# A change to a kernel

A Trainium2 kernel in raw Bass. Each change is traced through the code before it is run; then its result is given, and at the end why.

## The inputs

From the reference program:

~~~python
kernel_name = 'mk_flamingo_gated_d2_seqx_r8_1c8099'
~~~

The reference program's inputs, by name, type and shape:

~~~text
x: float32 [8, 128, 128]
ctx_1024: float32 [8, 128, 128]
mask_BxS2_bf0: bool [8, 128]
g_xattn: float32 [2]
g_ffn: float32 [2]
L0_xattn_Wq: float32 [128, 1024]
L0_xattn_Wk: float32 [128, 1024]
L0_xattn_Wv: float32 [128, 1024]
L0_xattn_Wo: float32 [1024, 128]
L0_xattn_bo: float32 [128]
L0_ffn_gate_w: float32 [12, 128]
L0_ffn_expert_bias: float32 [12]
L0_ffn_w1: float32 [8, 256, 128]
L0_ffn_w2: float32 [8, 128, 256]
L1_xattn_Wq: float32 [128, 128]
L1_xattn_bq: float32 [128]
L1_xattn_Wk: float32 [128, 128]
L1_xattn_bk: float32 [128]
L1_xattn_Wv: float32 [128, 128]
L1_xattn_bv: float32 [128]
L1_xattn_Wo: float32 [128, 128]
L1_xattn_bo: float32 [128]
L1_ffn_router_w: float32 [128, 8]
L1_ffn_router_b: float32 [8]
L1_ffn_routed_w1: float32 [8, 128, 64]
L1_ffn_routed_w3: float32 [8, 128, 64]
L1_ffn_routed_w2: float32 [8, 64, 128]
L1_ffn_shared_w1: float32 [2, 128, 64]
L1_ffn_shared_w3: float32 [2, 128, 64]
L1_ffn_shared_w2: float32 [2, 64, 128]
~~~

## The kernel

This version passes the check below. Parts that the changes do not touch are left out, as marked.

~~~python
from contextlib import ExitStack
import concourse.bass as bass
from concourse import mybir
F32 = mybir.dt.float32
F32R = mybir.dt.float32r
BF16 = mybir.dt.bfloat16
U8 = mybir.dt.uint8
ALU = mybir.AluOpType
ACT = mybir.ActivationFunctionType
X = mybir.AxisListType.X
P = 128
B = 8
T = B * P
HALF = T // 2
HB = B // 2
H4 = 4
G = 4
DH0 = 64
SCALE0 = DH0 ** -0.5
DH1 = 8
SCALE1 = DH1 ** -0.5
GR = H4 * DH1
E0, E0F, F0 = 12, 8, 256
E1, E1S = 8, 10
F1 = 64
C0 = F0 // P
C1 = E1S * F1 // P
MASKED = -float(2 ** 100)
EPS = 1e-5
N0 = 6
N1 = 2
def build(nc, x, ctxT, mask, g_x, g_f, w0, wo0, bo0, gw0, gb0, f0w1, f0w2,
          wqk1, bqk1, wv1, bv1, wo1, bo1, gw1, gb1, f1w13, f1w2,
          ident, causal, lo_row, head_row, rev0, rev1, out):
    with ExitStack() as ctx:
        def sb(name, shape, dt=F32):
            return ctx.enter_context(nc.sbuf_tensor(name, shape, dt))
        def sem(name):
            return ctx.enter_context(nc.semaphore(name))
# ... lines 40 to 67 left out
        w_raw = sb("w_raw", [P, 768])
        w_hi = sb("w_hi", [P, 768], F32R)
        w_lo = sb("w_lo", [P, 768], F32R)
        wo_st = sb("wo_st", [P, 2, 2, P])
        wo1_st = sb("wo1_st", [P, P])
        b_raw = sb("b_raw", [P, 2])
        bscale = sb("bscale", [P, 2])
# ... lines 75 to 93 left out
        oT = sb("oT", [P, 2, HALF])
# ... lines 95 to 100 left out
        gateT = sb("gateT", [E0, HALF])
        gbc = [sb(f"gbc{h}", [P, E0F, HALF]) for h in range(2)]
        hid = sb("hid", [P, 2, C0, HALF])
        y_g = sb("y_g", [P, 2, HALF])
        gate_dram = nc.dram_tensor("gate_dram", (4, E0, HALF), F32, kind="Internal").ap()
        bank = [ctx.enter_context(nc.psum_tensor(f"bank{i}", [P, 512], F32)) for i in range(8)]
        S_BANK, T_BANK, M_BANK, O_BANK, L_BANK = bank[0:2], bank[2:4], bank[4:6], bank[6], bank[7]
        def heads(b):
            return b[:, :].rearrange("p (h k) -> p h k", h=H4)
        def half(h):
            return slice(HALF * h, HALF * (h + 1))
        def seqs(h):
            return slice(HB * h, HB * (h + 1))
        in_x, in_ctx, in_w, in_mask, in_misc, in_f0, in_w1, in_f1 = (
            sem(n) for n in ("in_x", "in_ctx", "in_w", "in_mask", "in_misc", "in_f0", "in_w1", "in_f1"))
        consts, ctx_split, mask_done, tanh_done = (
            sem(n) for n in ("consts", "ctx_split", "mask_done", "tanh_done"))
        order = {e: [sem(f"{e}_order"), 0] for e in ("dve", "pool")}
        def link(eng, name, ins):
            c = order[name]
            c[1] += 1
            ins.then_inc(c[0], 1)
            eng.wait_ge(c[0], c[1])
        def named(prefix, names):
            return {n: sem(f"{prefix}_{n}") for n in names.split()}
        ln = [named(f"n{n}", "accT_t xz res stat rstd xn xnT_p xnT_hi xnT") for n in range(4)]
        at = [named(f"a{n}", "w_in w_split wo_in b_in b_split proj q_ready k_ready v_p v_ready "
                    "scores nmax exp rsum probs_n probsT_p probsT o_p oT y_p acc "
                    "q_free k_free q_hi k_hi k_s") for n in range(2)]
        ex = [named(f"f{n}", "w_in w_split wo_in h_p hid up y_p y_g acc "
                    "logit_p diff ediff gate gateT_p gateT gate_out gbc") for n in range(2)]
        fin_t, fin, stored = sem("fin_t"), sem("fin"), sem("stored")
        block = ctx.enter_context(nc.Block())
        @block.sync
        def _(sp):
            def spread(dst, src, n, s):
                sp.dma_start(dst, src.rearrange("(a t) -> a t", a=1).to_broadcast([P, n])).then_inc(s, 16)
            sp.dma_start(x_sb[:, seqs(0), :], x.rearrange("b t d -> t b d")[:, seqs(0), :]).then_inc(in_x, 16)
            sp.dma_start(ctx_f[:], ctxT).then_inc(in_ctx, 16)
            sp.dma_start(w_raw[:], w0[0]).then_inc(at[0]["w_in"], 16)
            sp.dma_start(id_sb[:], ident).then_inc(in_w, 16)
            spread(mask_u8[:], mask, T, in_mask)
# ... lines 143 to 151 left out
            def row(src, i):
                return src[i] if isinstance(i, int) else src[bass.ds(i, 1)].rearrange("a p n -> (a p) n")
            def attention_weights(n, w_src, width, wo_src, wo_dst, b_src=None):
                a = at[n]
                def step(s, i, ahead):
                    if ahead is not None:
                        sp.wait_ge(a["w_split"], 2 * s + 2)
                        sp.dma_start(w_raw[:, 0:width], row(w_src, ahead)).then_inc(a["w_in"], 16)
                        if b_src is not None:
                            sp.wait_ge(a["b_split"], s + 1)
                            sp.dma_start(b_raw[:], row(b_src, ahead)).then_inc(a["b_in"], 16)
                    if not (isinstance(s, int) and s == 0):
                        sp.wait_ge(a["y_p"], s)
                    sp.dma_start(wo_dst, row(wo_src, i)).then_inc(a["wo_in"], 16)
                step(0, 0, 1)
                with sp.Fori(1, G - 1) as i:
                    step(i, i, i + 1)
                step(G - 1, G - 1, 0)
                with sp.Fori(0, G - 1) as i:
                    step(i + G, i, i + 1)
                step(2 * G - 1, G - 1, None)
            def expert_weights(n, w_src, w2_src, w2_width, last_wo):
                f = ex[n]
                steps = w_src.shape[0]
                for u in range(2 * steps):
                    e, side = u % steps, u % 2
                    if u >= 2:
                        sp.wait_ge(f["w_split"], 2 * (u - 1))
                    if u:
                        sp.wait_ge(f["w_in"], 16 * u)
                    sp.dma_start(w_raw[:, 256 * side:256 * side + 256], w_src[e]).then_inc(f["w_in"], 16)
                    if u == 0:
                        sp.wait_ge(*last_wo)
                    if u >= 2:
                        sp.wait_ge(f["y_p"], u - 1)
                    if u:
                        sp.wait_ge(f["wo_in"], 16 * u)
                    sp.dma_start(wo_st[:, side].rearrange("p c n -> p (c n)")[:, 0:w2_width], w2_src[e]
                                 ).then_inc(f["wo_in"], 16)
            attention_weights(0, w0, 768, wo0, wo_st[:, 0].rearrange("p c n -> p (c n)"))
            sp.dma_start(wv1_sb[:], wv1).then_inc(in_w1, 16)
            spread(bv1_sb[:], bv1, P, in_w1)
            sp.dma_start(gw_sb[1][:], gw1).then_inc(in_f1, 16)
            spread(gb_sb[1][:], gb1, E1, in_f1)
            spread(rev_sb[1][:], rev1, E1, in_f1)
            sp.wait_ge(at[0]["w_split"], 4 * G)
            expert_weights(0, f0w1, f0w2, 256, (at[0]["y_p"], 2 * G))
            sp.wait_ge(ex[0]["w_split"], 4 * E0F)
            sp.dma_start(w_raw[:, 0:256], wqk1[0]).then_inc(at[1]["w_in"], 16)
            sp.dma_start(b_raw[:], bqk1[0]).then_inc(at[1]["b_in"], 16)
            attention_weights(1, wqk1, 256, wo1, wo1_st[0:GR, :], bqk1)
            sp.wait_ge(at[1]["w_split"], 4 * G)
            sp.wait_ge(ex[0]["y_p"], 2 * E0F)
            expert_weights(1, f1w13, f1w2, P, (ex[0]["y_p"], 2 * E0F))
            for h in range(2):
                sp.wait_ge(fin, h + 1)
                sp.dma_start(out.rearrange("b t d -> t b d")[:, seqs(h), :], xn[:, seqs(h), :]).then_inc(stored, 16)
            sp.wait_ge(stored, 32)
        @block.gpsimd
        def _(pool):
            g = nc.gpsimd
            for dst, value in ((neg_half[:], -0.5), (kpad[:], 0.0), (vpad[:], 0.0), (v1pad[:], 0.0),
                               (oT1[:], 0.0), (wo1_st[:], 0.0), (bscale[:, 0:1], SCALE1), (bscale[:, 1:2], 1.0)):
                g.memset(dst, value).then_inc(consts, 1)
            def split_lo(s, width, u, side=0):
                sl = slice(256 * side, 256 * side + width)
                pool.wait_ge(s["w_split"], 2 * u + 1)
                g.tensor_tensor(w_lo[:, sl], w_raw[:, sl], w_hi[:, sl].bitcast(F32), ALU.subtract
                                ).then_inc(s["w_split"], 1)
            def norm(n, h):
                s = ln[n]
                pool.wait_ge(s["stat"], h + 1)
                if n == h == 0:
                    pool.wait_ge(consts, 8)
                link(pool, "pool", g.tensor_scalar(var_eps[:, seqs(h)], mv[:, seqs(h), 1], EPS, None, ALU.add))
                g.tensor_tensor(rstd[:, seqs(h)], var_eps[:, seqs(h)], neg_half[:, seqs(h)], ALU.pow
                                ).then_inc(s["rstd"], 1)
            def zero_experts(h):
                pool.wait_ge(ex[0]["gate"], 2 * h + 2)
                g.tensor_tensor(xz[:, seqs(h), :], xn[:, seqs(h), :],
                                wzero[:, seqs(h)].unsqueeze(2).to_broadcast([P, HB, P]), ALU.mult
                                ).then_inc(ln[2]["xz"], 1)
            def normalise(a, s, t):
                pool.wait_ge(a["rsum"], HB * s + t + 1)
                if t >= 2:
                    pool.wait_ge(a["probsT_p"], HB * s + t - 1)
                g.tensor_tensor(probs_n[:, t % 2], probs[:, t % 2],
                                rsum[:, t % 2, :].unsqueeze(2).to_broadcast([P, H4, P]), ALU.mult
                                ).then_inc(a["probs_n"], 1)
            def main(n, s, ahead, layer=None):
                for t in range(HB):
                    normalise(at[n], s, t)
                    if t == 1 and layer:
                        norm(*layer)
                    if t == 2 and ahead:
                        split_lo(at[n], 768 if n == 0 else 256, s + 1)
            def attention(n, layers):
                split_lo(at[n], 768 if n == 0 else 256, 0)
                for h in range(2):
                    main(n, G * h, True, layers[h])
                    main(n, G * h + 1, True)
                    if h and n == 0:
                        zero_experts(0)
                    with pool.Fori(G * h + 2, G * h + G - h) as s:
                        main(n, s, True)
                main(n, 2 * G - 1, False)
            def expert(n, u, ahead):
                f = ex[n]
                if ahead:
                    split_lo(f, 256, u + 1, (u + 1) % 2)
                if n == 0 and u % E0F:
                    pool.wait_ge(f["y_g"], u + 1)
                    pool.wait_ge(f["acc"], u)
                    h = u // E0F
                    g.tensor_tensor(accT[:, half(h)], accT[:, half(h)], y_g[:, u % 2, :], ALU.add
                                    ).then_inc(f["acc"], 1)
            def experts(n, hooks):
                steps = E0F if n == 0 else C1
                split_lo(ex[n], 256, 0)
                for u in range(2 * steps):
                    expert(n, u, u + 1 < 2 * steps)
                    if u in hooks:
                        hooks[u]()
            norm(0, 0)
            attention(0, ((0, 1), (1, 0)))
            experts(0, {0: lambda: norm(1, 1), 5: lambda: zero_experts(1), E0F: lambda: norm(2, 0)})
            attention(1, ((2, 1), (3, 0)))
            experts(1, {0: lambda: norm(3, 1)})
        @block.scalar
        def _(act):
            sc = nc.scalar
            def split_hi(s, width, u, used, side=0):
                if used is not None:
                    act.wait_ge(*used)
                act.wait_ge(s["w_in"], 16 * u + 16)
                sl = slice(256 * side, 256 * side + width)
                sc.activation(w_hi[:, sl], w_raw[:, sl], ACT.Copy).then_inc(s["w_split"], 1)
            def xnT_hi_copy(n, h):
                act.wait_ge(ln[n]["xnT_p"], h + 1)
                sc.activation(xnT_hi[:, half(h)], L_BANK[:], ACT.Copy).then_inc(ln[n]["xnT_hi"], 1)
            def softmax(a, s, t):
                act.wait_ge(a["nmax"], HB * s + t + 1)
                if t >= 2:
                    act.wait_ge(a["probs_n"], HB * s + t - 1)
                for h in range(H4):
                    sc.activation(probs[:, t % 2, h, :], heads(S_BANK[t % 2])[:, h, :], ACT.Exp,
                                  bias=nmax[:, t % 2, h:h + 1], accum_out=sums[:, t % 2, h:h + 1]
                                  ).then_inc(a["exp"], 1)
            def queries0(s, p):
                a = at[0]
                act.wait_ge(a["proj"], N0 * s + 2 * p + 2)
                sc.activation(qT[:, p, :], M_BANK[1][:], ACT.Copy, scale=SCALE0).then_inc(a["q_ready"], 1)
            def values0(s, j):
                a = at[0]
                act.wait_ge(a["proj"], N0 * s + 5 + j)
                dst = vpad[:, 2 * j:2 * j + 2].rearrange("p b (c h) d -> p (b c) (h d)", h=2)
                src = M_BANK[j][:].rearrange("p (m d) -> p m d", m=4)
                for hh in range(2):
                    sc.activation(dst[:, :, 192 * hh:192 * hh + DH0], src[:, :, DH0 * hh:DH0 * (hh + 1)], ACT.Copy
                                  ).then_inc(a["v_ready"], 1)
            def junction0(s):
                for p in range(2):
                    queries0(s, p)
            def junction1(s):
                a = at[1]
                act.wait_ge(a["proj"], N1 * s + 1)
                act.wait_ge(a["b_split"], s + 1)
                sc.activation(k1f[:], M_BANK[0][:], ACT.Identity, bias=bqk[:, 1:2]).then_inc(a["k_free"], 1)
                act.wait_ge(a["proj"], N1 * s + 2)
                sc.activation(q1f[:], M_BANK[1][:], ACT.Identity, bias=bqk[:, 0:1], scale=SCALE1
                              ).then_inc(a["q_free"], 1)
            def main(n, s, ahead, diff=None):
                a = at[n]
                for t in range(HB):
                    softmax(a, s, t)
                    if n == 0 and t < 2:
                        values0(s, t)
                    if t == 1 and diff:
                        best_difference(*diff)
                    if t == 2 and ahead:
                        split_hi(a, 768 if n == 0 else 256, s + 1,
                                 (a["proj"], (N0 if n == 0 else N1) * (s + 1)))
            def best_difference(n, h):
                act.wait_ge(ex[n]["diff"], h + 1)
                sc.activation(rs[:, 3, :], rs[:, 2, :], ACT.Exp).then_inc(ex[n]["ediff"], 1)
            def gates_out(n, h):
                f, rows = ex[n], E0 if n == 0 else E1S
                act.wait_ge(f["gateT_p"], h + 1)
                if h or n:
                    prev, k = (ex[n], 16 * h) if h else (ex[0], 32)
                    act.wait_ge(prev["gate_out"], k)
                sc.activation(gateT[0:rows, :], L_BANK[0:rows, :], ACT.Copy).then_inc(f["gateT"], 1)
                act.wait_ge(f["gateT"], h + 1)
                act.dma_start(gate_dram[2 * n + h, 0:rows, :], gateT[0:rows, :]).then_inc(f["gate_out"], 16)
            def gates_in_(n, h):
                f = ex[n]
                act.wait_ge(f["gate_out"], 16 * (h + 1))
                if n == 0:
                    act.dma_start(gbc[h][:], gate_dram[h:h + 1, 0:E0F, :].to_broadcast([P, E0F, HALF])
                                  ).then_inc(f["gbc"], 32)
                else:
                    rows = gate_dram[2 + h:3 + h, 0:E1S, :].rearrange("a (c j) t -> a j c t", j=2)
                    for j in range(2):
                        act.dma_start(gbc[h][F1 * j:F1 * (j + 1), 0:C1, :],
                                      rows[:, j].to_broadcast([F1, C1, HALF])).then_inc(f["gbc"], 16)
            def attention(n, junction, layers):
                a = at[n]
                split_hi(a, 768 if n == 0 else 256, 0, None if n == 0 else (ex[0]["h_p"], 4 * E0F))
                for h in range(2):
                    layer, route = layers[h]
                    junction(G * h)
                    main(n, G * h, True)
                    junction(G * h + 1)
                    xnT_hi_copy(*layer)
                    main(n, G * h + 1, True, route)
                    if route:
                        gates_out(*route)
                    with act.Fori(G * h + 2, G * h + G - h) as s:
                        junction(s)
                        main(n, s, True)
                junction(2 * G - 1)
                main(n, 2 * G - 1, False)
                gates_in_(n, 0)
            def expert(n, u, ahead):
                f = ex[n]
                for c in range(C0 if n == 0 else 1):
                    act.wait_ge(f["h_p"], 2 * u + c + 1)
                    if u >= 2:
                        act.wait_ge(f["y_p"], u - 1)
                    sc.activation(hid[:, u % 2, c, :], bank[2 * (u % 2) + c][:], ACT.Silu).then_inc(f["hid"], 1)
                if ahead:
                    split_hi(f, 256, u + 1, (f["h_p"], 2 * u) if u else None, (u + 1) % 2)
            def experts(n, hooks):
                steps = E0F if n == 0 else C1
                split_hi(ex[n], 256, 0, (at[n]["proj"], 2 * G * (N0 if n == 0 else N1)))
                for u in range(2 * steps):
                    expert(n, u, u + 1 < 2 * steps)
                    for hook in hooks.get(u, ()):
                        hook()
            act.wait_ge(in_ctx, 16)
            sc.activation(ctxT_hi[:], ctx_f[:], ACT.Copy).then_inc(ctx_split, 1)
            act.wait_ge(in_misc, 96)
            sc.activation(tanh_g[:], gates_in[:], ACT.Tanh).then_inc(tanh_done, 1)
            xnT_hi_copy(0, 0)
            act.wait_ge(consts, 8)
            attention(0, junction0, (((0, 1), None), ((1, 0), (0, 0))))
            experts(0, {2: [lambda: xnT_hi_copy(1, 1)], 3: [lambda: best_difference(0, 1)],
                        4: [lambda: gates_out(0, 1)], 5: [lambda: gates_in_(0, 1)],
                        E0F + 2: [lambda: xnT_hi_copy(2, 0)]})
            attention(1, junction1, (((2, 1), None), ((3, 0), (1, 0))))
# ... lines 402 to 404 left out
        def _(dve):
# ... lines 406 to 426 left out
            def normed(n, h):
                dve.wait_ge(ln[n]["rstd"], h + 1)
                dve.wait_ge(ln[n]["stat"], h + 1)
                for b in range(HB * h, HB * (h + 1)):
                    v.tensor_scalar(xn[:, b, :], x_sb[:, b, :], mv[:, b, 0:1], rstd[:, b:b + 1],
                                    ALU.subtract, ALU.mult).then_inc(ln[n]["xn"], 1)
            def xnT_lo_copy(n, h):
                s = ln[n]
                dve.wait_ge(s["xnT_hi"], h + 1)
                v.tensor_tensor(xnT_lo[:, half(h)], L_BANK[:], xnT_hi[:, half(h)].bitcast(F32), ALU.subtract
                                ).then_inc(s["xnT"], 1)
                v.tensor_copy(xnT[:, half(h)], L_BANK[:]).then_inc(s["xnT"], 1)
            def route_best(n, h):
# ... lines 440 to 443 left out
                L = logit[:, :, 0:ne]
# ... lines 445 to 447 left out
                def first_best(src, best, onehot):
                    link(dve, "dve", v.tensor_reduce(rs[:, best, :], src, X, ALU.max))
                    link(dve, "dve", v.tensor_tensor(t_(2), src, wide(rs[:, best, :]), ALU.is_equal))
                    link(dve, "dve", v.tensor_tensor(t_(2), t_(2), over(rev_sb[n]), ALU.mult))
                    link(dve, "dve", v.tensor_reduce(rs[:, 7, :], t_(2), X, ALU.max))
                    link(dve, "dve", v.tensor_tensor(t_(onehot), t_(2), wide(rs[:, 7, :]), ALU.is_equal))
# ... lines 454 to 473 left out
            def tile_max(a, s, t):
                dve.wait_ge(a["scores"], HB * s + t + 1)
                v.tensor_reduce(nmax[:, t % 2, :], heads(S_BANK[t % 2]), X, ALU.max, negate=True
                                ).then_inc(a["nmax"], 1)
            def tile_rsum(a, s, t):
                dve.wait_ge(a["exp"], H4 * (HB * s + t + 1))
                if t >= 2:
                    dve.wait_ge(a["probs_n"], HB * s + t - 1)
                v.reciprocal(rsum[:, t % 2, :], sums[:, t % 2, :]).then_inc(a["rsum"], 1)
            def tile_probsT(a, s, t):
                dve.wait_ge(a["probsT_p"], HB * s + t + 1)
                if t >= 2:
                    dve.wait_ge(a["o_p"], HB * s + t - 1)
                v.tensor_copy(probsT[:, t % 2], heads(T_BANK[t % 2])).then_inc(a["probsT"], 1)
            def tile_oT(n, s, t):
                a = at[n]
                dve.wait_ge(a["o_p"], HB * s + t + 1)
                if n == 0:
                    v.tensor_copy(oT[:, :, P * t:P * (t + 1)], O_BANK[:, 0:2 * P].rearrange("p (a q) -> p a q", a=2)
                                  ).then_inc(a["oT"], 1)
                else:
                    v.tensor_copy(oT1[0:GR, P * t:P * (t + 1)], O_BANK[0:GR, 0:P]).then_inc(a["oT"], 1)
            def add_output(n, s, first, h):
                a = at[n]
                dve.wait_ge(a["y_p"], s + 1)
                if first:
                    v.tensor_scalar(accT[:, half(h)], M_BANK[0][:], col[:, n:n + 1], None, ALU.add).then_inc(a["acc"], 1)
                else:
                    dve.wait_ge(a["acc"], s)
                    v.tensor_tensor(accT[:, half(h)], M_BANK[0][:], accT[:, half(h)], ALU.add).then_inc(a["acc"], 1)
            def keys0(s, p):
                a = at[0]
                dve.wait_ge(a["proj"], N0 * s + 2 * p + 1)
                src = M_BANK[0][:].rearrange("p (b k) -> p b k", b=HB)
                for hh in range(2):
                    rows = slice(DH0 * hh, DH0 * (hh + 1))
                    v.tensor_copy(kpad[rows, p, :, hh, :], src[rows]).then_inc(a["k_ready"], 1)
# ... lines 511 to 523 left out
            def biases1(s):
                a = at[1]
                dve.wait_ge(a["b_in"], 16 * s + 16)
                if not (isinstance(s, int) and s == 0):
                    dve.wait_ge(a["q_free"], s)
                v.tensor_tensor(bqk[:], b_raw[:], bscale[:], ALU.mult).then_inc(a["b_split"], 1)
# ... lines 530 to 569 left out
            def main(n, s, h, other, first, mid=(), end=()):
                a = at[n]
                tile_max(a, s, 0)
                tile_max(a, s, 1)
                tile_rsum(a, s, 0)
                if other is not None:
                    add_output(n, s - 1, first, other)
                tile_max(a, s, 2)
                tile_rsum(a, s, 1)
                for work in mid:
                    work()
                tile_probsT(a, s, 0)
                tile_max(a, s, 3)
                tile_rsum(a, s, 2)
                tile_probsT(a, s, 1)
                tile_oT(n, s, 0)
                for work in end:
                    work()
            def attention(n, layers):
                for h in range(2):
                    layer, route = layers[h]
                    junction = (lambda s, tail, group, values=False: tail_and_keys0(s, tail)) if n == 0 else (
                        lambda s, tail, group, values=False: tail_and_keys1(s, tail, h, group, values))
                    s0 = G * h
                    junction(s0, h > 0, 0, True)
                    main(n, s0, h, 0 if h else None, False,
                         mid=[lambda: residual_stats(*layer)], end=[lambda: normed(*layer)])
                    junction(s0 + 1, True, 1)
                    xnT_lo_copy(*layer)
                    main(n, s0 + 1, h, h, True,
                         mid=[lambda: route_best(*route)] if route else (),
                         end=[lambda: route_gates(*route)] if route else ())
                    with dve.Fori(2, G) as i:
                        junction(i + s0, True, i)
                        main(n, i + s0, h, h, False)
                s, a = 2 * G - 1, at[n]
                tile_rsum(a, s, 3)
                tile_probsT(a, s, 2)
                tile_oT(n, s, 1)
                tile_probsT(a, s, 3)
                tile_oT(n, s, 2)
                tile_oT(n, s, 3)
                add_output(n, s, False, 1)
            def expert0(u):
                f, h, e = ex[0], u // E0F, u % E0F
                if u in (0, E0F):
                    dve.wait_ge(f["gbc"], 32 * (h + 1))
                dve.wait_ge(f["y_p"], u + 1)
                if e == 0:
                    v.tensor_tensor(accT[:, half(h)], M_BANK[u % 2][:], gbc[h][:, e, :], ALU.mult).then_inc(f["y_g"], 1)
                    dve.wait_ge(f["y_g"], u + 1)
                    v.engine_nop().then_inc(f["acc"], 1)
                else:
                    if u >= 2:
                        dve.wait_ge(f["acc"], u - 1)
                    v.tensor_tensor(y_g[:, u % 2, :], M_BANK[u % 2][:], gbc[h][:, e, :], ALU.mult
                                    ).then_inc(f["y_g"], 1)
            def expert1_hidden(u):
                f, h, e, side = ex[1], u // C1, u % C1, u % 2
                dve.wait_ge(f["hid"], u + 1)
                dve.wait_ge(f["h_p"], 2 * u + 2)
                v.tensor_tensor(hid[:, side, 1, :], hid[:, side, 0, :], bank[2 * side + 1][:], ALU.mult
                                ).then_inc(f["up"], 1)
                if e == 0:
                    dve.wait_ge(f["gbc"], 32 * (h + 1))
                dve.wait_ge(f["up"], 2 * u + 1)
                v.tensor_tensor(hid[:, side, 1, :], hid[:, side, 1, :], gbc[h][:, e, :], ALU.mult
                                ).then_inc(f["up"], 1)
# ... lines 638 to 641 left out
                    v.tensor_copy(accT[:, half(h)], M_BANK[u % 2][:]).then_inc(f["acc"], 1)
# ... lines 643 to 646 left out
            def finish(h):
                dve.wait_ge(fin_t, h + 1)
                v.scalar_tensor_tensor(xn[:, seqs(h), :], L_BANK[:].rearrange("p (b d) -> p b d", b=HB),
                                       tanh_g[:, 3:4], x_sb[:, seqs(h), :], ALU.mult, ALU.add).then_inc(fin, 1)
# ... lines 651 to 687 left out
        def _(pe):
            mm = nc.tensor.matmul
            def three(out_, w, m):
                mm(out_, w[0], m[0], start=True, stop=False)
                mm(out_, w[0], m[1], start=False, stop=False)
                return mm(out_, w[1], m[0], start=False, stop=True)
            def four_transposes(src):
                for b in range(HB):
                    ins = nc.tensor.transpose(L_BANK[:, P * b:P * (b + 1)], src(b), id_sb[:])
                return ins
            def acc_transposes(done, h):
                four_transposes(lambda b: accT[:, HALF * h + P * b:HALF * h + P * (b + 1)]).then_inc(done, 1)
            def xn_transposes(n, h):
                pe.wait_ge(ln[n]["xn"], HB * (h + 1))
                four_transposes(lambda b: xn[:, HB * h + b, :]).then_inc(ln[n]["xnT_p"], 1)
            def logits(n, h):
                ne = E0 if n == 0 else E1
                pe.wait_ge(ln[2 * n + 1]["xnT"], 2 * (h + 1))
                for b in range(HB):
                    o = HALF * h + P * b
                    ins = mm(L_BANK[:, ne * b:ne * (b + 1)], xnT[:, o:o + P], gw_sb[n][:], start=True, stop=True)
                ins.then_inc(ex[n]["logit_p"], 1)
            def gate_transposes(n, h):
                rows = E0 if n == 0 else E1S
                pe.wait_ge(ex[n]["gate"], (2 if n == 0 else 1) * (h + 1))
                for b in range(HB):
                    ins = nc.tensor.transpose(L_BANK[0:rows, P * b:P * (b + 1)], gate[:, b, 0:rows], id_sb[:])
                ins.then_inc(ex[n]["gateT_p"], 1)
# ... lines 716 to 731 left out
            def project_values0(s, h, j):
                a = at[0]
                pe.wait_ge(a["k_ready"], 4 * s + 4) if j == 0 else pe.wait_ge(a["q_ready"], 2 * s + 2)
                for c in range(2):
                    o = HALF * h + P * (2 * j + c)
                    ins = three(M_BANK[j][:, 256 * c:256 * (c + 1)], [m[:, o:o + P] for m in (ctxT_hi, ctxT_lo)],
                                (w_hi[:, 512:768], w_lo[:, 512:768]))
                ins.then_inc(a["proj"], 1)
# ... lines 740 to 770 left out
            def values(n, s, t, h=None):
                a = at[n]
                if t == 0:
                    pe.wait_ge(a["v_ready"], 4 * s + 4 + (h + 1 if n else 0))
                pe.wait_ge(a["probsT"], HB * s + t + 1)
                if not (isinstance(s, int) and s == 0 and t == 0):
                    pe.wait_ge(a["oT"], HB * s + t)
                for hd in range(H4):
                    if n == 0:
                        ins = mm(O_BANK[:, P * (hd // 2):P * (hd // 2 + 1)], vpad[:, t, hd, :], probsT[:, t % 2, hd, :],
                                 start=(hd % 2 == 0), stop=(hd % 2 == 1))
                    else:
                        ins = mm(O_BANK[0:GR, 0:P], v1pad[:, t, hd, :], probsT[:, t % 2, hd, :],
                                 start=(hd == 0), stop=(hd == H4 - 1))
                ins.then_inc(a["o_p"], 1)
            def output(n, s, bank_read):
                a = at[n]
                pe.wait_ge(a["oT"], HB * (s + 1))
                pe.wait_ge(a["wo_in"], 16 * s + 16)
                pe.wait_ge(*bank_read)
                if n == 0:
                    for p in range(2):
                        ins = mm(M_BANK[0][:], wo_st[:, 0, p, :], oT[:, p, :], start=(p == 0), stop=(p == 1))
                else:
                    ins = mm(M_BANK[0][:], wo1_st[:], oT1[:], start=True, stop=True)
                ins.then_inc(a["y_p"], 1)
            def junction0(s, h, tail, values_too=False):
                keys_queries0(s, h, 0)
# ... lines 799 to 836 left out
            def main(n, s, h, add, after_output=(), after_scores=(), end=()):
                a, scores = at[n], scores0 if n == 0 else scores1
                scores(s, h, 0)
                if n == 0:
                    project_values0(s, h, 0)
                scores(s, h, 1)
                if n == 0:
                    project_values0(s, h, 1)
                if add:
                    output(n, s - 1, (a["v_ready"], 4 * s + 2) if n == 0 else (a["k_free"], s + 1))
                for work in after_output:
                    work()
                scores(s, h, 2)
                for work in after_scores:
                    work()
                turn(n, s, 0)
                scores(s, h, 3)
                turn(n, s, 1)
                values(n, s, 0, h)
                for work in end:
                    work()
            def attention(n, layers):
                junction = junction0 if n == 0 else junction1
                for h in range(2):
                    (m, mh), route = layers[h]
                    s0 = G * h
                    def sums_back():
                        if m == 1 or m == 3:
                            pe.wait_ge(at[n]["acc"], s0)
                            if m == 3:
                                pe.wait_ge(ln[2]["xnT"], 4)
                            else:
                                pe.wait_ge(ln[0]["xnT"], 4)
                            acc_transposes(ln[m]["accT_t"], mh)
                        elif m == 2:
                            pe.wait_ge(ex[0]["acc"], 2 * E0F)
                            pe.wait_ge(ln[2]["xnT"], 2)
                            acc_transposes(ln[m]["accT_t"], mh)
                    junction(s0, h, h > 0, True)
                    main(n, s0, h, h > 0, after_scores=[sums_back])
                    junction(s0 + 1, h, True)
                    if m == 0:
                        pe.wait_ge(ln[0]["xnT"], 2)
                    xn_transposes(m, mh)
                    main(n, s0 + 1, h, True, after_output=[lambda: logits(*route)] if route else (),
                         end=[lambda: gate_transposes(*route)] if route else ())
                    with pe.Fori(2, G) as i:
                        junction(i + s0, h, True)
                        main(n, i + s0, h, True)
                s = 2 * G - 1
                turn(n, s, 2)
                values(n, s, 1)
                turn(n, s, 3)
                values(n, s, 2)
                values(n, s, 3)
                output(n, s, (at[n]["v_ready"], 4 * s + 4) if n == 0 else (at[n]["k_free"], s + 1))
            def expert_hidden(n, u):
                f, side, h = ex[n], u % 2, u // (E0F if n == 0 else C1)
                pe.wait_ge(f["w_split"], 2 * u + 2)
                if u >= 2:
                    if n == 0:
                        pe.wait_ge(f["hid"], 2 * (u - 1))
                    else:
                        pe.wait_ge(f["up"], 2 * (u - 1))
                for c in range(2):
                    o = 256 * side + P * c
                    three(bank[2 * side + c][:], (w_hi[:, o:o + P], w_lo[:, o:o + P]),
                          [m[:, half(h)] for m in (xnT_hi, xnT_lo)]).then_inc(f["h_p"], 1)
            def expert_output(n, u):
                f, side = ex[n], u % 2
                pe.wait_ge(f["wo_in"], 16 * (u + 1))
                if u >= 2:
                    pe.wait_ge(f["y_g"] if n == 0 else f["acc"], u - 1)
                elif u == 0:
                    pe.wait_ge(at[n]["acc"], 2 * G)
                if n == 0:
                    pe.wait_ge(f["hid"], 2 * (u + 1))
                    for c in range(C0):
                        ins = mm(M_BANK[side][:], wo_st[:, side, c, :], hid[:, side, c, :],
                                 start=(c == 0), stop=(c == C0 - 1))
                else:
                    pe.wait_ge(f["up"], 2 * (u + 1))
                    ins = mm(M_BANK[side][:], wo_st[:, side, 0, :], hid[:, side, 1, :], start=True, stop=True)
                ins.then_inc(f["y_p"], 1)
            def experts(n, hooks):
                steps = 2 * (E0F if n == 0 else C1)
                expert_hidden(n, 0)
                for u in range(steps):
                    if u in hooks:
                        hooks[u]()
                    if u + 1 < steps:
                        expert_hidden(n, u + 1)
                    expert_output(n, u)
            def sums_back(m, h, complete, bank_read):
                pe.wait_ge(*complete)
                pe.wait_ge(*bank_read)
                acc_transposes(ln[m]["accT_t"] if m < 4 else fin_t, h)
# ... lines 934 to 938 left out
            experts(0, {
                0: lambda: sums_back(1, 1, (at[0]["acc"], 2 * G), (ex[0]["gateT"], 1)),
                2: lambda: xn_transposes(1, 1),
                3: lambda: logits(0, 1),
                5: lambda: gate_transposes(0, 1),
                E0F: lambda: None,
                E0F + 1: lambda: sums_back(2, 0, (ex[0]["acc"], E0F), (ex[0]["gateT"], 2)),
                E0F + 2: lambda: xn_transposes(2, 0)})
            attention(1, (((2, 1), None), ((3, 0), (1, 0))))
            experts(1, {
# ... lines 949 to 954 left out
def kernel(**inp):
# ... lines 956 to 960 left out
    w0 = np.stack([a[f"L0_xattn_W{n}"].reshape(P, G, 256) for n in "qkv"], 2).reshape(P, G, 768).transpose(1, 0, 2)
# ... lines 962 to 967 left out
    group = lambda bias: np.tile(bias.reshape(G, GR), (1, 4)).T
    four = lambda w: np.tile(w.reshape(G, GR, P).transpose(0, 2, 1), (1, 1, 4))
# ... lines 970 to 990 left out
    args = {k: nc.dram_tensor(f"in_{k}", v.shape, mybir.dt.from_np(v.dtype), kind="ExternalInput").ap()
            for k, v in arrays.items()}
    out = nc.dram_tensor("out_x", (B, P, P), F32, kind="ExternalOutput").ap()
# ... lines 994 to 997 left out
~~~

## The check

Each version is built for the chip and then run in the instruction-level simulator with its race detector on. The run must end, and the outputs must be finite and agree with the reference within bounds. A version can fail by a data race, a semaphore race, a deadlock, NaN or inf, wrong values, a read of memory that it has not written, or a refusal by the build. The simulator fills memory that was never written with NaN and refuses most reads of bytes that still belong to an earlier tile.

## Change 1, to the kernel above

~~~diff
--- before.py
+++ after.py
@@ -68,7 +68,7 @@
         w_raw = sb("w_raw", [P, 768])
         w_hi = sb("w_hi", [P, 768], F32R)
         w_lo = sb("w_lo", [P, 768], F32R)
-        wo_st = sb("wo_st", [P, 2, 2, P])
+        wo_st = sb("wo_st", [P, 2, P])
         wo1_st = sb("wo1_st", [P, P])
         b_raw = sb("b_raw", [P, 2])
         bscale = sb("bscale", [P, 2])
@@ -102,6 +102,10 @@
         gbc = [sb(f"gbc{h}", [P, E0F, HALF]) for h in range(2)]
         hid = sb("hid", [P, 2, C0, HALF])
         y_g = sb("y_g", [P, 2, HALF])
+        ew_hi = sb("ew_hi", [P, 2 * E0F * P], F32R)
+        ew_lo = sb("ew_lo", [P, 2 * E0F * P], F32R)
+        ew_raw = gbc[1][:].rearrange("p e t -> p (e t)")
+        ew2 = sb("ew2", [P, E0F, C0, P])
         gate_dram = nc.dram_tensor("gate_dram", (4, E0, HALF), F32, kind="Internal").ap()
         bank = [ctx.enter_context(nc.psum_tensor(f"bank{i}", [P, 512], F32)) for i in range(8)]
         S_BANK, T_BANK, M_BANK, O_BANK, L_BANK = bank[0:2], bank[2:4], bank[4:6], bank[6], bank[7]
@@ -127,7 +131,7 @@
         at = [named(f"a{n}", "w_in w_split wo_in b_in b_split proj q_ready k_ready v_p v_ready "
                     "scores nmax exp rsum probs_n probsT_p probsT o_p oT y_p acc "
                     "q_free k_free q_hi k_hi k_s") for n in range(2)]
-        ex = [named(f"f{n}", "w_in w_split wo_in h_p hid up y_p y_g acc "
+        ex = [named(f"f{n}", "w_in w_hi w_lo wo_in h_p hid up y_p y_g acc "
                     "logit_p diff ediff gate gateT_p gateT gate_out gbc") for n in range(2)]
         fin_t, fin, stored = sem("fin_t"), sem("fin"), sem("stored")
         block = ctx.enter_context(nc.Block())
@@ -170,39 +174,28 @@
                 with sp.Fori(0, G - 1) as i:
                     step(i + G, i, i + 1)
                 step(2 * G - 1, G - 1, None)
-            def expert_weights(n, w_src, w2_src, w2_width, last_wo):
-                f = ex[n]
-                steps = w_src.shape[0]
-                for u in range(2 * steps):
-                    e, side = u % steps, u % 2
-                    if u >= 2:
-                        sp.wait_ge(f["w_split"], 2 * (u - 1))
-                    if u:
-                        sp.wait_ge(f["w_in"], 16 * u)
-                    sp.dma_start(w_raw[:, 256 * side:256 * side + 256], w_src[e]).then_inc(f["w_in"], 16)
-                    if u == 0:
-                        sp.wait_ge(*last_wo)
-                    if u >= 2:
-                        sp.wait_ge(f["y_p"], u - 1)
-                    if u:
-                        sp.wait_ge(f["wo_in"], 16 * u)
-                    sp.dma_start(wo_st[:, side].rearrange("p c n -> p (c n)")[:, 0:w2_width], w2_src[e]
-                                 ).then_inc(f["wo_in"], 16)
-            attention_weights(0, w0, 768, wo0, wo_st[:, 0].rearrange("p c n -> p (c n)"))
+            def expert_weights(n, w_src, w2_src):
+                f, steps, width = ex[n], w_src.shape[0], w2_src.shape[2]
+                if n:
+                    sp.wait_ge(ex[0]["y_g"], 2 * E0F)
+                sp.dma_start(ew_raw[:, 0:2 * P * steps].rearrange("p (e n) -> p e n", e=steps),
+                             w_src.rearrange("e p n -> p e n")).then_inc(f["w_in"], 16)
+                if n:
+                    sp.wait_ge(ex[0]["y_p"], 2 * E0F)
+                sp.dma_start(ew2[:, 0:steps].rearrange("p e c n -> p e (c n)")[:, :, 0:width],
+                             w2_src.rearrange("e p n -> p e n")).then_inc(f["wo_in"], 16)
+            expert_weights(0, f0w1, f0w2)
+            attention_weights(0, w0, 768, wo0, wo_st[:].rearrange("p c n -> p (c n)"))
             sp.dma_start(wv1_sb[:], wv1).then_inc(in_w1, 16)
             spread(bv1_sb[:], bv1, P, in_w1)
             sp.dma_start(gw_sb[1][:], gw1).then_inc(in_f1, 16)
             spread(gb_sb[1][:], gb1, E1, in_f1)
             spread(rev_sb[1][:], rev1, E1, in_f1)
             sp.wait_ge(at[0]["w_split"], 4 * G)
-            expert_weights(0, f0w1, f0w2, 256, (at[0]["y_p"], 2 * G))
-            sp.wait_ge(ex[0]["w_split"], 4 * E0F)
             sp.dma_start(w_raw[:, 0:256], wqk1[0]).then_inc(at[1]["w_in"], 16)
             sp.dma_start(b_raw[:], bqk1[0]).then_inc(at[1]["b_in"], 16)
+            expert_weights(1, f1w13, f1w2)
             attention_weights(1, wqk1, 256, wo1, wo1_st[0:GR, :], bqk1)
-            sp.wait_ge(at[1]["w_split"], 4 * G)
-            sp.wait_ge(ex[0]["y_p"], 2 * E0F)
-            expert_weights(1, f1w13, f1w2, P, (ex[0]["y_p"], 2 * E0F))
             for h in range(2):
                 sp.wait_ge(fin, h + 1)
                 sp.dma_start(out.rearrange("b t d -> t b d")[:, seqs(h), :], xn[:, seqs(h), :]).then_inc(stored, 16)
@@ -213,8 +206,14 @@
             for dst, value in ((neg_half[:], -0.5), (kpad[:], 0.0), (vpad[:], 0.0), (v1pad[:], 0.0),
                                (oT1[:], 0.0), (wo1_st[:], 0.0), (bscale[:, 0:1], SCALE1), (bscale[:, 1:2], 1.0)):
                 g.memset(dst, value).then_inc(consts, 1)
-            def split_lo(s, width, u, side=0):
-                sl = slice(256 * side, 256 * side + width)
+            def split_experts(n, piece):
+                f, w = ex[n], (E0F if n == 0 else C1) * 2 * P // 4
+                sl = slice(w * piece, w * (piece + 1))
+                pool.wait_ge(f["w_hi"], piece + 1)
+                g.tensor_tensor(ew_lo[:, sl], ew_raw[:, sl], ew_hi[:, sl].bitcast(F32), ALU.subtract
+                                ).then_inc(f["w_lo"], 1)
+            def split_lo(s, width, u):
+                sl = slice(0, width)
                 pool.wait_ge(s["w_split"], 2 * u + 1)
                 g.tensor_tensor(w_lo[:, sl], w_raw[:, sl], w_hi[:, sl].bitcast(F32), ALU.subtract
                                 ).then_inc(s["w_split"], 1)
@@ -246,19 +245,18 @@
                     if t == 2 and ahead:
                         split_lo(at[n], 768 if n == 0 else 256, s + 1)
             def attention(n, layers):
-                split_lo(at[n], 768 if n == 0 else 256, 0)
                 for h in range(2):
                     main(n, G * h, True, layers[h])
+                    split_experts(n, 2 * h)
                     main(n, G * h + 1, True)
+                    split_experts(n, 2 * h + 1)
                     if h and n == 0:
                         zero_experts(0)
                     with pool.Fori(G * h + 2, G * h + G - h) as s:
                         main(n, s, True)
                 main(n, 2 * G - 1, False)
-            def expert(n, u, ahead):
+            def expert(n, u):
                 f = ex[n]
-                if ahead:
-                    split_lo(f, 256, u + 1, (u + 1) % 2)
                 if n == 0 and u % E0F:
                     pool.wait_ge(f["y_g"], u + 1)
                     pool.wait_ge(f["acc"], u)
@@ -266,25 +264,32 @@
                     g.tensor_tensor(accT[:, half(h)], accT[:, half(h)], y_g[:, u % 2, :], ALU.add
                                     ).then_inc(f["acc"], 1)
             def experts(n, hooks):
-                steps = E0F if n == 0 else C1
-                split_lo(ex[n], 256, 0)
-                for u in range(2 * steps):
-                    expert(n, u, u + 1 < 2 * steps)
+                for u in range(2 * (E0F if n == 0 else C1)):
+                    expert(n, u)
                     if u in hooks:
                         hooks[u]()
             norm(0, 0)
+            split_lo(at[0], 768, 0)
             attention(0, ((0, 1), (1, 0)))
             experts(0, {0: lambda: norm(1, 1), 5: lambda: zero_experts(1), E0F: lambda: norm(2, 0)})
+            split_lo(at[1], 256, 0)
             attention(1, ((2, 1), (3, 0)))
             experts(1, {0: lambda: norm(3, 1)})
         @block.scalar
         def _(act):
             sc = nc.scalar
-            def split_hi(s, width, u, used, side=0):
+            def split_experts(n, piece):
+                f, w = ex[n], (E0F if n == 0 else C1) * 2 * P // 4
+                sl = slice(w * piece, w * (piece + 1))
+                act.wait_ge(f["w_in"], 16)
+                if n and piece == 0:
+                    act.wait_ge(ex[0]["h_p"], 4 * E0F)
+                sc.activation(ew_hi[:, sl], ew_raw[:, sl], ACT.Copy).then_inc(f["w_hi"], 1)
+            def split_hi(s, width, u, used):
                 if used is not None:
                     act.wait_ge(*used)
                 act.wait_ge(s["w_in"], 16 * u + 16)
-                sl = slice(256 * side, 256 * side + width)
+                sl = slice(0, width)
                 sc.activation(w_hi[:, sl], w_raw[:, sl], ACT.Copy).then_inc(s["w_split"], 1)
             def xnT_hi_copy(n, h):
                 act.wait_ge(ln[n]["xnT_p"], h + 1)
@@ -346,6 +351,8 @@
             def gates_in_(n, h):
                 f = ex[n]
                 act.wait_ge(f["gate_out"], 16 * (h + 1))
+                if h:
+                    act.wait_ge(f["w_lo"], 4)
                 if n == 0:
                     act.dma_start(gbc[h][:], gate_dram[h:h + 1, 0:E0F, :].to_broadcast([P, E0F, HALF])
                                   ).then_inc(f["gbc"], 32)
@@ -355,15 +362,15 @@
                         act.dma_start(gbc[h][F1 * j:F1 * (j + 1), 0:C1, :],
                                       rows[:, j].to_broadcast([F1, C1, HALF])).then_inc(f["gbc"], 16)
             def attention(n, junction, layers):
-                a = at[n]
-                split_hi(a, 768 if n == 0 else 256, 0, None if n == 0 else (ex[0]["h_p"], 4 * E0F))
                 for h in range(2):
                     layer, route = layers[h]
                     junction(G * h)
                     main(n, G * h, True)
+                    split_experts(n, 2 * h)
                     junction(G * h + 1)
                     xnT_hi_copy(*layer)
                     main(n, G * h + 1, True, route)
+                    split_experts(n, 2 * h + 1)
                     if route:
                         gates_out(*route)
                     with act.Fori(G * h + 2, G * h + G - h) as s:
@@ -372,20 +379,17 @@
                 junction(2 * G - 1)
                 main(n, 2 * G - 1, False)
                 gates_in_(n, 0)
-            def expert(n, u, ahead):
+            def expert(n, u):
                 f = ex[n]
                 for c in range(C0 if n == 0 else 1):
                     act.wait_ge(f["h_p"], 2 * u + c + 1)
                     if u >= 2:
                         act.wait_ge(f["y_p"], u - 1)
                     sc.activation(hid[:, u % 2, c, :], bank[2 * (u % 2) + c][:], ACT.Silu).then_inc(f["hid"], 1)
-                if ahead:
-                    split_hi(f, 256, u + 1, (f["h_p"], 2 * u) if u else None, (u + 1) % 2)
             def experts(n, hooks):
                 steps = E0F if n == 0 else C1
-                split_hi(ex[n], 256, 0, (at[n]["proj"], 2 * G * (N0 if n == 0 else N1)))
                 for u in range(2 * steps):
-                    expert(n, u, u + 1 < 2 * steps)
+                    expert(n, u)
                     for hook in hooks.get(u, ()):
                         hook()
             act.wait_ge(in_ctx, 16)
@@ -394,7 +398,9 @@
             sc.activation(tanh_g[:], gates_in[:], ACT.Tanh).then_inc(tanh_done, 1)
             xnT_hi_copy(0, 0)
             act.wait_ge(consts, 8)
+            split_hi(at[0], 768, 0, None)
             attention(0, junction0, (((0, 1), None), ((1, 0), (0, 0))))
+            split_hi(at[1], 256, 0, (at[0]["proj"], 2 * G * N0))
             experts(0, {2: [lambda: xnT_hi_copy(1, 1)], 3: [lambda: best_difference(0, 1)],
                         4: [lambda: gates_out(0, 1)], 5: [lambda: gates_in_(0, 1)],
                         E0F + 2: [lambda: xnT_hi_copy(2, 0)]})
@@ -790,7 +796,7 @@
                 pe.wait_ge(*bank_read)
                 if n == 0:
                     for p in range(2):
-                        ins = mm(M_BANK[0][:], wo_st[:, 0, p, :], oT[:, p, :], start=(p == 0), stop=(p == 1))
+                        ins = mm(M_BANK[0][:], wo_st[:, p, :], oT[:, p, :], start=(p == 0), stop=(p == 1))
                 else:
                     ins = mm(M_BANK[0][:], wo1_st[:], oT1[:], start=True, stop=True)
                 ins.then_inc(a["y_p"], 1)
@@ -891,20 +897,24 @@
                 values(n, s, 3)
                 output(n, s, (at[n]["v_ready"], 4 * s + 4) if n == 0 else (at[n]["k_free"], s + 1))
             def expert_hidden(n, u):
-                f, side, h = ex[n], u % 2, u // (E0F if n == 0 else C1)
-                pe.wait_ge(f["w_split"], 2 * u + 2)
+                f, side = ex[n], u % 2
+                h, e = divmod(u, E0F if n == 0 else C1)
+                if u == 0:
+                    pe.wait_ge(f["w_hi"], 4)
+                    pe.wait_ge(f["w_lo"], 4)
                 if u >= 2:
                     if n == 0:
                         pe.wait_ge(f["hid"], 2 * (u - 1))
                     else:
                         pe.wait_ge(f["up"], 2 * (u - 1))
                 for c in range(2):
-                    o = 256 * side + P * c
-                    three(bank[2 * side + c][:], (w_hi[:, o:o + P], w_lo[:, o:o + P]),
+                    o = 2 * P * e + P * c
+                    three(bank[2 * side + c][:], (ew_hi[:, o:o + P], ew_lo[:, o:o + P]),
                           [m[:, half(h)] for m in (xnT_hi, xnT_lo)]).then_inc(f["h_p"], 1)
             def expert_output(n, u):
-                f, side = ex[n], u % 2
-                pe.wait_ge(f["wo_in"], 16 * (u + 1))
+                f, side, e = ex[n], u % 2, u % (E0F if n == 0 else C1)
+                if u == 0:
+                    pe.wait_ge(f["wo_in"], 16)
                 if u >= 2:
                     pe.wait_ge(f["y_g"] if n == 0 else f["acc"], u - 1)
                 elif u == 0:
@@ -912,11 +922,11 @@
                 if n == 0:
                     pe.wait_ge(f["hid"], 2 * (u + 1))
                     for c in range(C0):
-                        ins = mm(M_BANK[side][:], wo_st[:, side, c, :], hid[:, side, c, :],
+                        ins = mm(M_BANK[side][:], ew2[:, e, c, :], hid[:, side, c, :],
                                  start=(c == 0), stop=(c == C0 - 1))
                 else:
                     pe.wait_ge(f["up"], 2 * (u + 1))
-                    ins = mm(M_BANK[side][:], wo_st[:, side, 0, :], hid[:, side, 1, :], start=True, stop=True)
+                    ins = mm(M_BANK[side][:], ew2[:, e, 0, :], hid[:, side, 1, :], start=True, stop=True)
                 ins.then_inc(f["y_p"], 1)
             def experts(n, hooks):
                 steps = 2 * (E0F if n == 0 else C1)
~~~

### Trace

**Step 1. The diff in order.**
- `wo_st` shrinks to `[P, 2, P]`.
- New `ew_hi`, `ew_lo` (F32R) and `ew2`; `ew_raw` is a view of `gbc[1]`.
- `ex` semaphores: `w_split` becomes `w_hi` and `w_lo`.
- SP: `expert_weights` is two bulk DMAs per layer. Layer 0 goes before the attention weights. Layer 1 goes after the `wqk1[0]` and `bqk1[0]` loads, which no longer wait for the experts.
- Pool: `split_experts` pieces sit inside `attention`; `split_lo` loses `side`; layer 1's first `split_lo` follows `experts(0)`.
- ACT: `split_experts`; `gates_in_` waits `w_lo` 4 when `h`; the first `split_hi` of layer 1 precedes `experts(0)`.
- PE: `output` reads `wo_st[:, p, :]`; `expert_hidden` and `expert_output` index by `e`.

**Step 2. Shapes and space.** `gbc[1]` holds 8*512 = 4096 columns. Layer 0 fills 2*128*8 = 2048 of them and layer 1 fills 1280, given 5 steps (C1 = 10*64/128). The pieces are 2048/4 = 512 and 1280/4 = 320 columns, so four cover each exactly. `ew_hi` and `ew_lo` hold 2048 columns. In layer 0 the last `o` is 256*7+128 = 1920, ending at 2048; in layer 1 it is 1152, ending at 1280. `ew2` merges (c n) to 256 columns; layer 1 writes the first 128 and PE reads `ew2[:, e, 0, :]`, the same 128. The growth is 3*8192 - 1024 = 23552 bytes per partition. Declarations are left out, so the total cannot be formed. The printed buffers are about 60 KiB before the growth. Space stays a small unknown.

**Step 3. Operand legality.** ACT Copy goes SBUF to F32R SBUF. Pool subtracts SBUF operands with a `bitcast(F32)` and writes F32R, touching no PSUM. The DMAs keep partition as dim 0 and do not cast. The semaphore count is 14 + 36 + 52 + 36 + 3 = 141, below the 256 on the core, of which some are reserved.

**Step 4. Layer 0 raw weights against the gates: can `gates_in_(0, 1)` overwrite them too early?** SP writes `gbc[1]` and posts `w_in` 16. ACT waits `w_in` 16 for every piece and posts `w_hi` 1..4. Pool waits `w_hi` piece+1, reads `ew_raw`, and posts `w_lo` 1..4. The gate DMA waits `w_lo` 4, which covers Pool's four reads and, through `w_hi` 4, ACT's four. Layer 0, h=0 writes `gbc[0]`, which is not aliased. Closed by `act.wait_ge(f["w_lo"], 4)`.

**Step 5. Layer 1 raw weights against the gate readers.** SP waits `ex[0]["y_g"]` 16. DVE posts `y_g` once per u, also at u = 0 and 8, from the instruction that reads `gbc`. Sixteen posts cover u = 8..15 on `gbc[1]`. The earlier gate DMA landed before u=8, by the wait on `gbc` 64. Closed. Layer 1's `gates_in_(1, 1)` passes the same `w_lo` 4 test on `ex[1]`; its call site is left out, but the wait is in the function.

**Step 6. `ew_hi`, `ew_lo` and `ew2` reuse.** ACT's layer 1 piece 0 waits `ex[0]["h_p"]` 32; PE posts 2 per u over 16 u's, so 32 is the last read. Pieces 1..3 follow on ACT. Pool's first new `ew_lo` write waits layer 1's `w_hi` 1, behind that same wait. `ew2` is rewritten after `ex[0]["y_p"]` 16, its last reader. PE first reads `ew_hi` and `ew_lo` after `w_hi` 4 and `w_lo` 4, and `ew2` after `wo_in` 16. Each of those DMA semaphores carries one DMA, so the full 16 means landed, as the Trainium skill's DMA page requires.

**Step 7. `w_raw`, `w_hi`, `w_lo` are now handed over early.** SP waits `at[0]["w_split"]` 16: 8 steps of two posts, so both splitters have read the last layer 0 weights. It then loads `wqk1[0]`. ACT rewrites `w_hi` after `at[0]["proj"]` 8*6 = 48, the last projection, and posts `w_split` 1. Pool's `split_lo(at[1], 256, 0)` waits for 1, hence also behind proj 48, and posts 2. The next `w_raw` load waits 2; the next `split_hi` waits proj 2 and `w_in` 32, then posts 3. No post overlaps another. `b_raw` has no earlier user.

**Step 8. Which orders did the removed `w_split` waits give PE?** The old first wait of `expert_hidden(0, 0)` put it behind ACT's attention work. Now it writes banks 0 and 1, the S banks, perhaps while ACT's last exp reads? `values(n, s, 3)` waits `probsT` 32. DVE posts that after `probsT_p` 32, and the transpose of `probs_n` rests on rsum 32, exp 128 and nmax 32. Part of this runs through `turn`, which is left out, but `normalise` waits `rsum` and `tile_rsum` waits `exp` in print. The T banks are read by the same `probsT` copies. M banks are held by `at[n]["acc"]` 8. For `xnT_hi` and `xnT_lo`, half 0, `logits(0, 0)` already waited `ln[1]["xnT"]` 2, and `xnT_lo_copy` waited `xnT_hi`. Half 1 is used from u=8; `logits(0, 1)` is hook 3. Closed.

**Step 9. `hid` and side banks without ACT's removed waits.** `hid` at u=2 still waits `y_p` 1, and a middle u=9 waits `y_p` 8. PE's u=2 banks wait `hid` 2; u=15 waits `hid` 28. These never rested on the removed split.

**Step 10. Can the new order lock?** ACT waits `at[1]["w_in"]` 16 before `experts(0)`. SP's preceding waits are `y_p` 7 and `w_split` 16 of attention 0, none of an expert. Pool's piece 0 waits `w_hi` 1; ACT posts it after `main(0, 0)`, whose tile 3 needs `probs_n` 2, already issued by Pool. Piece 3 on ACT comes before `gates_out`, and Pool's comes before `zero_experts(0)`; neither waits on the other's later work. In layer 1, SP sits at `y_g` 16 and `y_p` 16 while DVE and PE run `experts(0)`, which needs nothing more from SP. Then `ew_raw` arrives, and `step(0, 0, 1)` waits `w_split` 2, posted by Pool after `experts(0)`. ACT needs `w_in` 32 only at t=2 of `main(1, 0)`, and `ex[1]["w_in"]` after it. All progress.

**Step 11. `wo_st` and values.** Layer 0 `wo_st` loads still wait `y_p` s, and only `output` reads it. The expert index wraps through `divmod(u, 8)` or `divmod(u, 5)`, so u=8 rereads expert 0, matching `u % steps` before. The arithmetic per expert is the same.

**Step 12. Forecast.** No fault was found. The riskiest access is `ew_raw` inside `gbc[1]`, closed by `w_lo` 4 one way and `ex[0]["y_g"]` 16 the other. Unseen declarations and `turn` leave a small doubt. The version should pass.

Verdict before the run: it passes the check (chance of passing: 90 in 100).

### Result

The version failed with a semaphore race.

~~~text
SemaphoreRace: DVE (I-1847) increments semaphore 211:f0_acc from 8 to 9 and is not ordered after Pool (I-400)'s wait for it >= 7, which can be met by Pool (I-397) (incremented it to 7) and also by this update: on hardware the wait may pass after either.
~~~

## Trying a fix

`f0_acc` has two posters. DVE posts 1 at u = 0 and 9 at u = 8; Pool posts 2 to 8 for u = 1 to 7. Pool's wait for 7 belongs to u = 7, whose own add posts 8. DVE at u = 8 waits only `gbc`, `y_p` 9 and its own `y_g` 9, so nothing holds its `engine_nop` behind Pool's wait. Formerly PE issued `expert_hidden(0, 9)` before `expert_output(0, 8)`, and it waited `w_split` 20, which Pool posted in `expert(0, 8)`, after that wait. The change removed this link. DVE must see count u before its post; a wait beside the nop supplies that and leaves the `accT` product free. Ordering behind count 8 also protects PE's `acc` 8 wait in `sums_back`. No other printed expert semaphore shows this slip.

~~~diff
--- before.py
+++ after.py
@@ -625,4 +625,6 @@
                     v.tensor_tensor(accT[:, half(h)], M_BANK[u % 2][:], gbc[h][:, e, :], ALU.mult).then_inc(f["y_g"], 1)
                     dve.wait_ge(f["y_g"], u + 1)
+                    if u:
+                        dve.wait_ge(f["acc"], u)
                     v.engine_nop().then_inc(f["acc"], 1)
                 else:
~~~

DVE's post of 9 now follows Pool's post of 8, which follows Pool's wait for 7. The new wait cannot lock: Pool's u = 7 add needs `y_g` 8, already posted, and Pool's earlier `gate` 4 is also needed by PE before `y_p` 9. DVE already waits `acc` 8 at u = 9. No space or semaphore is added. The remaining risk is another order, in left-out lines, that rested on the removed splits. Chance of passing: 87 in 100.

The patched version passed the check.

The pass confirms that a wait for `acc` 8 before the u = 8 `engine_nop` orders DVE's post behind Pool's; the patched version was not run on a chip. It cures the fault and keeps the change whole. It gives up little: DVE may no longer run past the nop while Pool's u = 7 add is open, though the u = 9 product waited for that count already.

## Why change 1 failed

The deciding rule: an increment that a wait did not count, but by which the wait can also be met, must be ordered after the wait, or after the increments it counted. With two engines posting one count, each hand-over needs such an order; before the change, the one from Pool to DVE at u = 8 had it only indirectly, through the per-trip weight splits.

A chip could be harmed (not run): one post from u=0, six from Pool and the early nop make 8, so DVE's u=9 may overwrite `y_g[:, 1]`, and `sums_back(2, 0, ...)` may transpose `accT`, before Pool's u=7 add finishes.

The trace in hindsight. Step 8 asked "Which orders did the removed `w_split` waits give PE?" but tested only PE's own banks and operands, at the start of the experts and, for `xnT_hi` and `xnT_lo`, at u=8. It assumed the per-u `pe.wait_ge(f["w_split"], 2 * u + 2)` ordered nothing further downstream.

No step counted `ex[0]["acc"]`, though both producers are printed: the `engine_nop` in `expert0` and the add in Pool's `expert`. Writing out u=6, 7 and 8 would have shown that DVE's last wait on that semaphore before its second nop was for 6.

Step 10 checked only for lock-up, and step 11's "The arithmetic per expert is the same" left out when each add is counted. Step 9's bank and `hid` waits are right as far as they go. Step 12's closing forecast, "The version should pass", is therefore wrong. The semaphore total of 141 and the `w_lo` 4 and `y_g` 16 closures recount correctly, and the patched version leaves them as they were.

To carry over. When a change hoists per-iteration weight splits and drops their waits, list each semaphore that two engines increment in that loop. At the hand-over trip, check that one producer's post is still ordered after each pending wait, on any engine, that must not count it, or after the increments which that wait counts.
